# A change to a kernel

A Trainium2 kernel in raw Bass. Each change is traced through the code before it is run; then its result is given, and at the end why.

## The inputs

From the reference program:

~~~python
kernel_name = 'mk_flamingo_gated_d1_seqx_r8_a8e2fe'
~~~

The reference program's inputs, by name, type and shape:

~~~text
x: float32 [4, 256, 256]
ctx_2048: float32 [4, 256, 256]
g_xattn: float32 [1]
g_ffn: float32 [1]
L0_xattn_ln_w: float32 [256]
L0_xattn_ln_b: float32 [256]
L0_xattn_wq: float32 [2048, 256]
L0_xattn_wq_scale: float32 []
L0_xattn_q_in_scale: float32 [256]
L0_xattn_wqx: float32 [2048, 256]
L0_xattn_wqx_scale: float32 []
L0_xattn_qx_in_scale: float32 [256]
L0_xattn_wk: float32 [1024, 256]
L0_xattn_wk_scale: float32 []
L0_xattn_k_in_scale: float32 [256]
L0_xattn_wv: float32 [1024, 256]
L0_xattn_wv_scale: float32 []
L0_xattn_v_in_scale: float32 [256]
L0_xattn_w_kv_x: float32 [2048, 256]
L0_xattn_qln_w: float32 [128]
L0_xattn_qln_b: float32 [128]
L0_xattn_kln_w: float32 [128]
L0_xattn_kln_b: float32 [128]
L0_xattn_qxln_w: float32 [128]
L0_xattn_qxln_b: float32 [128]
L0_xattn_kxln_w: float32 [128]
L0_xattn_kxln_b: float32 [128]
L0_xattn_wproj: float32 [256, 4096]
L0_xattn_proj_w_scale: float32 []
L0_xattn_proj_in_scale: float32 []
L0_xattn_proj_smooth: float32 [4096]
L0_ffn_gate_w: float32 [64, 256]
L0_ffn_gate_up_proj: float32 [64, 256, 192]
L0_ffn_down_proj: float32 [64, 96, 256]
L0_ffn_shared_gate_w: float32 [192, 256]
L0_ffn_shared_up_w: float32 [192, 256]
L0_ffn_shared_down_w: float32 [256, 192]
~~~

## The kernel

This version passes the check below. Parts that the changes do not touch are left out, as marked.

~~~python
import concourse.bass as bass
from concourse import mybir
from contextlib import ExitStack
def flamingo_kernel(nc: bass.Bass, t: dict, out: bass.AP):
    F32 = mybir.dt.float32
    F32R = mybir.dt.float32r
    BF16 = mybir.dt.bfloat16
    U16 = mybir.dt.uint16
    ALU = mybir.AluOpType
    ACT = mybir.ActivationFunctionType
    AX = mybir.AxisListType
    P = 128
    NB, SEQ, H = t["x"].shape
    D = t["L0_xattn_qln_w"].shape[0]
    G = t["L0_xattn_wk"].shape[0] // D
    HPG = t["L0_xattn_wq"].shape[0] // D // G
# ... lines 17 to 19 left out
    HC = H // P
    NTYPE = 2
    EPS = 1e-5
    E, _, I2 = t["L0_ffn_gate_up_proj"].shape
    I = I2 // 2
    SI = t["L0_ffn_shared_gate_w"].shape[0]
    K = 6
    CAP = 64
    NPAIR = E // 2
    RING = 4
    VRING = 5
    XW = H + E + 2
    FP8_MAX = 448.0
    SM_SCALE = float(D) ** -0.5
    assert (NB, SEQ, H, D, G, HPG) == (4, 256, 256, 128, 8, 2)
# ... lines 35 to 38 left out
    with ctx:
        def sb(name, shape, dt=F32, of=attn_mem):
            return of.enter_context(nc.sbuf_tensor(name, shape, dt))
        def sem(name):
            return ctx.enter_context(nc.semaphore(name))
        ident = sb("ident", [P, P], of=ctx)
# ... lines 45 to 51 left out
        x_sb = sb("x_sb", [P, NT, H], of=ctx)
        w_raw = sb("w_raw", [P, 8, H], of=ctx)
# ... lines 54 to 56 left out
        w_up_a = sb("w_up_a", [P, 2, 2, HC, I2], of=ctx)
        w_down_a = sb("w_down_a", [I, 2, 2, H], of=ctx)
        wq0_raw = w_up_a[:, :, :, :, :].rearrange("p u e c j -> p (u e c j)")[:, 0:4 * H].rearrange(
            "p (r h) -> p r h", h=H)
        wp_raw = sb("wp_raw", [P, 2, NTYPE, HPG * D])
        xq = sb("xq", [P, NB, 4, HC, SEQ], F32R)
        ctxT = sb("ctxT", [P, 2, HC, T], F32R)
# ... lines 64 to 67 left out
        wscale = sb("wscale", [P, 4, HC])
        LNW, LNB, INS, QW, KW, SMO = 0, 2, 4, 12, 16, 20
        acc = sb("acc", [P, NT, H])
        yT = acc[:, :, :].rearrange("p (b c) h -> p b c h", b=NB)
        wkvT = sb("wkvT", [P, 2, HC, NTYPE, 4 * P], F32R)
        wqT = sb("wqT", [P, 2, 2, HC, 4 * P], F32R)
        wpT = sb("wpT", [P, 2, 2, NTYPE * HPG, H], F32R)
# ... lines 75 to 107 left out
        def sm(name, shape, dt=F32):
            return sb(name, shape, dt, of=ctx)
        xs = sm("xs", [P, NT, XW])
        gateT = sm("gateT", [P, HC, E])
        nlmax = sm("nlmax", [P, NT])
        lsum = sm("lsum", [P, NT])
        lrec = sm("lrec", [P, NT])
        hxT = sm("hxT", [P, HC, T])
        w_up_b = sm("w_up_b", [P, 2, 2, HC, I2])
        w_down_b = sm("w_down_b", [I, 2, 2, H])
        w_up = [w_up_a[:, 0], w_up_a[:, 1], w_up_b[:, 0], w_up_b[:, 1]]
        w_down = [w_down_a[:, 0], w_down_a[:, 1], w_down_b[:, 0], w_down_b[:, 1]]
        sguT = sm("sguT", [P, HC, 2 * SI])
        sdT = sm("sdT", [SI // 2, 2, H])
        sg_act = sm("sg_act", [P, 2, SI])
        s_up = sm("s_up", [P, 2, SI])
        s_act = sm("s_act", [P, 2, SI])
        s_actT = sm("s_actT", [SI // 2, 2, 2, P])
        lsh = sm("lsh", [P, NT, E])
        lexp = sm("lexp", [P, NT, E])
        top8 = sm("top8", [P, NT, 8])
        marked = sm("marked", [P, NT, E + 2])
        mask = sm("mask", [P, NT // 2, 2, E])
        iota_t = sm("iota_t", [P, T])
        from_end = sm("from_end", [P, T // 2])
        rank = sm("rank", [P, T // 2])
        cand = sm("cand", [P, 2 * CAP])
        firsts = sm("firsts", [E, CAP])
        tok = sm("tok", [E, CAP])
        pick = sm("pick", [E, 2, NPAIR])
        tok_slot = sm("tok_slot", [P, NPAIR])
        idx_all = sm("idx_all", [P, NPAIR], mybir.dt.uint32)
        idx_cur = sm("idx_cur", [P, RING], mybir.dt.uint32)
# ... lines 141 to 147 stand in the diff
        eo = sm("eo", [P, 2, H], F32R)
        onehot = sm("onehot", [P, 2, T], F32R)
        rows_dram = nc.dram_tensor("rows_dram", [T + 1, XW], F32, kind="Internal").ap()
        out_ps = ctx.enter_context(nc.psum_tensor("out_ps", [P, NT, H], F32))
        work_ps = ctx.enter_context(nc.psum_tensor("work_ps", [P, 4, 512], F32))
        vec_loaded = sem("vec_loaded")
        scal_loaded = sem("scal_loaded")
        x_loaded = [sem(f"x_loaded{b}") for b in range(NB)]
        ctx_loaded = sem("ctx_loaded")
        w_loaded = [sem("w_loaded0"), sem("w_loaded1")]
        wq0_loaded = sem("wq0_loaded")
        wp_loaded = sem("wp_loaded")
        memset_done = sem("memset_done")
        const_ready = sem("const_ready")
# ... lines 162 to 205 left out
        wx_loaded = [sem(f"wx_loaded{i}") for i in range(RING)]
# ... lines 207 to 234 left out
        gx_loaded = [sem(f"gx_loaded{i}") for i in range(RING)]
        gxT_filled = sem("gxT_filled")
        gxT_ready = sem("gxT_ready")
        w_slot_ready = sem("w_slot_ready")
        up_done = sem("up_done")
        silu_ready = sem("silu_ready")
        hid_ready = sem("hid_ready")
# ... lines 242 to 244 left out
        eo_hi_ready = sem("eo_hi_ready")
        eo_ready = sem("eo_ready")
        onehot_ready = sem("onehot_ready")
        combined = sem("combined")
# ... lines 249 to 268 left out
        def weight_fills(i, slot):
            j, at = i // 8, i % 8
            nxt = j + 1 < G // 2
            if at == 6 and nxt:
                return [("KV", c, x, j + 1) for c, x in {1: KV_ORDER[0:1], 2: KV_ORDER[1:3], 3: KV_ORDER[3:4]}[slot]]
            if at == 7 and nxt:
                return {2: [("WQ", 0, 2 * j + 2)], 3: [("WQ", 1, 2 * j + 2)]}.get(slot, [])
            if j < G // 2 and at in (0, 2, 3) and slot < 3:
                return [{0: ("WQ", slot - 1, 2 * j + 1), 2: ("WP", slot - 1, 2 * j), 3: ("WP", slot - 1, 2 * j + 1)}[at]]
# ... lines 278 to 286 left out
                names += weight_fills(i, 3)
                names += [("TKs", s0.n)] if s0 and s0.gi == 0 else []
                names += [("O", i - 3)] if i >= 3 else []
                names += [("Vs", s1.a)] if s1 else []
                names += [("TQ", s0.a)] if s0 else []
                names += [("TKx", s0.n)] if s0 and s0.gi == 0 else []
            names += [("O", NSUB - 1)]
            return names
        FILL_AT = {name: i for i, name in enumerate(all_fills())}
        class Fill:
            def __init__(self, *name):
                i = FILL_AT[name]
                self.bank, self.filled, self.free, self.drained = i % 2, i + 1, i // 2, i // 2 + 1
# ... lines 300 to 309 stand in the diff
        def qk_parts(x):
            if x in ("TKs", "TKx"):
                return qk_f[:, 1, :], [kT[:, part, int(x == "TKx"), :, :].rearrange("p a b -> p (a b)")
                                       for part in range(2)]
            return qk_f[:, 0, :], [qT[:, part, int(x == "TX"), :, :].rearrange("p a b -> p (a b)") for part in range(2)]
        VECTORS = [("L0_xattn_ln_w", 0), ("L0_xattn_ln_b", 2), ("L0_xattn_q_in_scale", 4), ("L0_xattn_k_in_scale", 6),
                   ("L0_xattn_v_in_scale", 8), ("L0_xattn_qx_in_scale", 10), ("L0_xattn_proj_smooth", 20),
                   ("L0_xattn_qln_w", 12), ("L0_xattn_qln_b", 13), ("L0_xattn_qxln_w", 14), ("L0_xattn_qxln_b", 15),
                   ("L0_xattn_kln_w", 16), ("L0_xattn_kln_b", 17), ("L0_xattn_kxln_w", 18), ("L0_xattn_kxln_b", 19)]
        def load_vectors(eng, vectors):
            for name, row in vectors:
                n = t[name].shape[0] // P
                eng.dma_start(vec_rows[row:row + n, :], t[name].rearrange("(r p) -> r p", p=P)).then_inc(vec_loaded, 16)
        @block.sync
        def _(sp):
# ... lines 325 to 391 left out
            for u in range(2, RING):
# ... lines 393 to 398 left out
            with sp.Fori(1, NIT) as it:
                for u in range(RING):
                    sp.wait_ge(down_done, it * RING + (u - RING + 1))
                    load_pair(it * RING + u, u)
# ... lines 403 to 408 left out
        def _(pool):
            nc.gpsimd.memset(vec_rows[:, :], 0.0).then_inc(rows_clear, 1)
            nc.gpsimd.memset(ident[:, :], 0.0).then_inc(memset_done, 1)
# ... lines 412 to 414 left out
            for m, fill in ((ident, 1.0), (center, 1.0 - 1.0 / D)):
                nc.gpsimd.affine_select(out=m[:, :], in_=m[:, :], compare_op=ALU.not_equal, fill=fill,
                                        base=0, pattern=[[-1, P]], channel_multiplier=1).then_inc(const_ready, 1)
            def ln_rstd(b):
                pool.wait_ge(var8_ready, b + 1)
                nt = slice(TPB * b, TPB * (b + 1))
# ... lines 421 to 429 left out
            def rstd_of(seq, last, w):
                at = slice(0, 4) if w == 4 else slice(4, 12)
                pool.wait_ge(ss_ready, seq + 1)
                pool.sem_inc(pool_turn, 1)
                nc.gpsimd.tensor_scalar(var8[:, at], ss[:, at], 1.0 / D, EPS, ALU.mult, ALU.add
                                        ).then_inc(pool_chain, 1)
                pool.wait_ge(pool_chain, seq + 1)
                wait(pool, qk_normed, last + 1)
                nc.gpsimd.tensor_tensor(rstd[:, at], var8[:, at], minus_half[:, 0:w], ALU.pow
# ... lines 439 to 443 left out
            def p_norm(s, r):
                pool.wait_ge(rsum_ready, s.m + (r + 1))
                pool.sem_inc(pool_turn, 1)
                for st in range(TPB):
                    ins = nc.gpsimd.tensor_scalar(p_sb[:, r, st, :], p_sb[:, r, st, :], rsum[:, r, st:st + 1], 1.0,
                                                  ALU.mult, ALU.mult)
# ... lines 450 to 457 left out
            def f_pow(b):
                pool.wait_ge(f_var_ready, b + 1)
                nt = slice(TPB * b, TPB * (b + 1))
# ... lines 461 to 464 left out
            for i in range(NSUB + MAXLAG):
# ... lines 466 to 486 left out
                if i == NSUB:
                    pool.wait_ge(qk_normed, 2 * NSUB)
                    nc.gpsimd.memset(xs[:, :, H + E:], -1.0).then_inc(fillers_ready, 1)
# ... lines 490 to 501 left out
            def shared_mult(n):
                pool.wait_ge(shared_silu_ready, n + 1)
                wait(pool, shared_T_filled, n - 1)
                nc.gpsimd.tensor_tensor(s_act[:, n % 2, :], s_up[:, n % 2, :], sg_act[:, n % 2, :],
                                        ALU.mult).then_inc(shared_act_ready, 1)
# ... lines 507 to 510 left out
            def gathers(it, first):
                if not first:
                    for u in range(RING):
                        pool.wait_ge(gx_loaded[u], it * 16)
                        pool.sem_inc(pool_turn, 1)
                    nc.gpsimd.tensor_copy(idx_cur[:, :], idx_all[:, bass.ds(it * RING, RING)]).then_inc(idx_copied, 1)
                    pool.wait_ge(idx_copied, it)
                    pool.sem_inc(pool_turn, 1)
                idx = idx_all if first else idx_cur
                for u in range(RING):
                    if not first:
                        pool.wait_ge(gxT_filled, it * RING + (u - RING + 1))
                        pool.sem_inc(pool_turn, 1)
                        pool.wait_ge(w_slot_ready, it * RING + (u - RING + 1))
                        pool.sem_inc(pool_turn, 1)
                    nc.gpsimd.indirect_dma_start(gx[:, u, :], None, rows_dram[:, :],
# ... lines 527 to 529 left out
            with pool.Fori(1, NIT) as it:
                gathers(it, False)
        @block.scalar
        def _(act):
            def ctx_hi(i):
                act.wait_ge(ctxT_filled, i + 1)
                nc.scalar.activation(ctxT[:, 0, i // 2, (i % 2) * 512:(i % 2 + 1) * 512],
                                     pT_ps[:, i % 2, :, :].rearrange("p a b -> p (a b)"), ACT.Copy
                                     ).then_inc(ctxhi_ready, 1)
            def ln_out(b):
                act.wait_ge(vec_ready, 1)
                act.wait_ge(hT_filled, b + 1)
                for c in range(HC):
                    ins = nc.scalar.activation(yT[:, b, c, :], s_ps[:, b % 2, c, :], ACT.Identity,
                                               scale=vec[:, LNW + c:LNW + c + 1], bias=vec[:, LNB + c:LNB + c + 1])
                ins.then_inc(yT_ready, 1)
            def quant_y(b):
                act.wait_ge(yT_ready, b + 1)
                wait(act, xq_ready, b - 1)
                for ty in range(4):
                    for c in range(HC):
                        ins = nc.scalar.activation(q_y[b % 2][:, ty * HC + c, :], yT[:, b, c, :], ACT.Copy,
                                                   scale=rvec[:, INS + 2 * ty + c:INS + 2 * ty + c + 1])
                ins.then_inc(y_ready, 1)
            def kv_hi(c, x, j):
# ... lines 555 to 560 left out
                if x == 0:
                    nc.scalar.activation(dst[:, 0:256], src[:, 0:256], ACT.Copy, scale=wscale[:, 1, c:c + 1])
                    nc.scalar.activation(dst[:, 256:512], src[:, 256:512], ACT.Copy, scale=wscale[:, 2, c:c + 1]
                                         ).then_inc(whi_ready, 1)
                else:
                    nc.scalar.activation(dst, src, ACT.Copy).then_inc(whi_ready, 1)
            def wq_hi(c, g):
# ... lines 568 to 573 left out
                nc.scalar.activation(dst[:, 0:256], src[:, 0:256], ACT.Copy, scale=wscale[:, 0, c:c + 1])
                nc.scalar.activation(dst[:, 256:512], src[:, 256:512], ACT.Copy, scale=wscale[:, 3, c:c + 1]
# ... lines 576 to 595 left out
            def wp_hi(ty, g):
                f = Fill("WP", ty, g)
                act.wait_ge(aux_filled, f.filled)
                nc.scalar.activation(wpT[:, g % 2, 0, 2 * ty:2 * ty + 2, :].rearrange("p a b -> p (a b)"),
                                     aux_ps[:, f.bank, :], ACT.Copy).then_inc(wphi_ready, 1)
            def weights_hi(i, slot):
                for kind, a, *at in weight_fills(i, slot):
                    {"KV": kv_hi, "WQ": wq_hi, "WP": wp_hi}[kind](a, *at)
            def squares_kv(n, t):
                seq = kv_seq(n, t)
                act.wait_ge(proj_done, seq + 1)
                wait(act, ss_ready, seq)
                nc.scalar.activation(sq[:, 0:4 * D].rearrange("p (a b) -> p a b", a=2), proj_ps[:, :, 0:2 * D],
                                     ACT.Square).then_inc(sq_ready, 1)
            def squares_q(s):
                seq = q_seq(s.a)
                act.wait_ge(proj_done, seq + 1)
                wait(act, ss_ready, seq)
                nc.scalar.activation(sq[:, :].rearrange("p (a b) -> p a b", a=2), proj_ps[:, :, :],
                                     ACT.Square).then_inc(sq_ready, 1)
            def evac_v(n, t):
                at = 2 * n + t
                if at == 3:
                    act.wait_ge(xq_ready, NB)
                if at >= VRING:
                    act.wait_ge(aux_filled, Fill("Vx", 2 * ((at - VRING) // 2) + 1).filled)
                nc.scalar.activation(v_sb[:, at % VRING, :, :, :].rearrange("p y g d -> p y (g d)"),
                                     proj_ps[:, :, 2 * D:4 * D], ACT.Copy).then_inc(v_ready, 1)
            def evac_Tq(s, ty):
# ... lines 625 to 628 left out
                wait(act, qk_lo_ready["TX" if ty == 0 else "TQ"], s.a + ty)
                w = QW + 2 * ty
                nc.scalar.activation(qk_f[:, 0, :], aux_ps[:, f.bank, :],
                                     ACT.Identity, scale=vec[:, w:w + 1], bias=vec[:, w + 1:w + 2]
                                     ).then_inc(aux_free[f.bank], 1)
            def evac_Tk(n, ty):
# ... lines 635 to 638 left out
                wait(act, qk_lo_ready["TKx" if ty == 0 else "TKs"], n + ty)
                w = KW + 2 * ty
                nc.scalar.activation(qk_f[:, 1, :], aux_ps[:, f.bank, :],
                                     ACT.Identity, scale=vec[:, w:w + 1], bias=vec[:, w + 1:w + 2]
                                     ).then_inc(aux_free[f.bank], 1)
            def q_hi(s, ty):
# ... lines 645 to 647 left out
                wait(act, s_ready, s.m - (0 if ty else 2))
                full, (hi, lo) = qk_parts(x)
                nc.scalar.activation(hi, full, ACT.Copy).then_inc(qk_hi_ready[x], 1)
            def k_hi(n, ty):
# ... lines 652 to 654 left out
                wait(act, s_ready, 8 * n - (0 if ty else 2))
                full, (hi, lo) = qk_parts(x)
                nc.scalar.activation(hi, full, ACT.Copy).then_inc(qk_hi_ready[x], 1)
            def exps(s, r):
                act.wait_ge(max_ready, s.m + (r + 1))
                wait(act, pT_filled, s.m + (r - 3))
# ... lines 661 to 665 left out
            def y_of(s, ty):
# ... lines 667 to 670 left out
                wait(act, magic_ready, s.a * 2 + (ty - 1))
                for h in range(HPG):
                    at = SMO + (ty * G + s.g) * HPG + h
                    ins = nc.scalar.activation(y_bf[:, ty, h * SEQ:(h + 1) * SEQ],
                                               aux_ps[:, f.bank, h * SEQ:(h + 1) * SEQ], ACT.Copy,
                                               scale=rvec[:, at:at + 1])
                ins.then_inc(aux_free[f.bank], 1)
            def shared_T(n):
                act.wait_ge(shared_T_filled, n + 1)
                nc.scalar.activation(s_actT[:, n % 2, :, :].rearrange("p a s -> p (a s)"),
                                     work_ps[0:SI // 2, 3, 0:2 * P], ACT.Copy).then_inc(shared_T_ready, 1)
            def evac_fT(i):
                act.wait_ge(fT_filled, i + 1)
                if i == 0:
                    nc.scalar.activation(gateT[:, :, :].rearrange("p c e -> p (c e)"), proj_ps[:, 0, 0:HC * E],
                                         ACT.Copy).then_inc(fT_ready, 1)
                else:
                    nc.scalar.activation(hxT[:, :, (i - 1) * SEQ:i * SEQ],
                                         proj_ps[:, F_BANK[i], :].rearrange("p (c k) -> p c k", c=HC), ACT.Copy
# ... lines 690 to 742 left out
            for i, (dst, src) in enumerate((
                    (sguT[:, 0, :], work_ps[:, 1, 0:2 * SI]), (sguT[:, 1, :], work_ps[:, 2, 0:2 * SI]),
                    (sdT[:, :, :].rearrange("p a h -> p (a h)"), work_ps[0:SI // 2, 3, :]))):
                act.wait_ge(prep_filled, i + 1)
                nc.scalar.activation(dst, src, ACT.Copy).then_inc(prep_ready, 1)
            evac_fT(4)
            act.wait_ge(lsh_ready, 2)
            nc.scalar.activation(lexp[:, NT // 2:, :], lsh[:, NT // 2:, :], ACT.Exp).then_inc(lexp_ready, 1)
            for n in range(NT):
                act.wait_ge(shared_up_done, n + 1)
                wait(act, shared_act_ready, n - 1)
                nc.scalar.activation(s_up[:, n % 2, :], work_ps[:, 1 + n % 2, SI:2 * SI], ACT.Copy)
                nc.scalar.activation(sg_act[:, n % 2, :], work_ps[:, 1 + n % 2, 0:SI], ACT.Silu
                                     ).then_inc(shared_silu_ready, 1)
# ... lines 757 to 784 stand in the diff
            pairs(NIT - 1, "last")
        @block.vector
        def _(dve):
            chain = [0]
            def link(ins):
                chain[0] += 1
                ins.then_inc(dve_chain, 1)
                dve.wait_ge(dve_chain, chain[0])
            def ln_stats(b):
                tiles = range(TPB * b, TPB * (b + 1))
                dve.wait_ge(x_loaded[b], 16)
                for n in tiles:
                    ins = nc.vector.bn_stats(stat[:, n, :], x_sb[:, n, :])
                link(ins)
# ... lines 799 to 801 left out
                nt = slice(TPB * b, TPB * (b + 1))
                nc.vector.tensor_scalar(mv[:, nt, 1], mv[:, nt, 1], 1.0 + EPS, EPS * EPS, ALU.mult, ALU.add
                                        ).then_inc(var8_ready, 1)
            def ln_norm(b):
                dve.wait_ge(rstd8_ready, b + 1)
                for n in range(TPB * b, TPB * (b + 1)):
                    ins = nc.vector.tensor_scalar(h_sb[:, n, :], x_sb[:, n, :], mv[:, n, 0:1], rs8[:, n:n + 1],
                                                  ALU.subtract, ALU.mult)
                ins.then_inc(h_ready, 1)
            def vectors():
                dve.wait_ge(vec_filled, 1)
                link(nc.vector.tensor_copy(vec[:, :], proj_ps[:, 0, 0:52]))
                link(nc.vector.tensor_scalar(vec[:, QW:QW + 4], vec[:, QW:QW + 4], SM_SCALE, None, ALU.mult))
                nc.vector.reciprocal(rvec[:, INS:INS + 8], vec[:, INS:INS + 8])
                nc.vector.reciprocal(rvec[:, SMO:SMO + 32], vec[:, SMO:SMO + 32]).then_inc(vec_ready, 1)
            def weight_scales():
                dve.wait_ge(scal_loaded, 16 * len(SCALARS))
                for i in range(4):
                    ins = nc.vector.tensor_scalar(wscale[:, i, :], vec[:, INS + 2 * i:INS + 2 * i + 2],
                                                  scal[:, i:i + 1], None, ALU.mult)
                ins.then_inc(wscale_ready, 1)
            def quant_exponents(b):
                y, mg = q_y[b % 2], q_mg[b % 2]
                dve.wait_ge(y_ready, b + 1)
                wait(dve, xq_ready, b - 1)
                link(nc.vector.tensor_scalar(y, y, FP8_MAX, -FP8_MAX, ALU.min, ALU.max))
                link(nc.vector.tensor_scalar(mg.bitcast(U16), y.bitcast(U16), 0x7F80, None, ALU.bitwise_and))
            def quant_round(b):
                y, mg = q_y[b % 2], q_mg[b % 2]
                link(nc.vector.tensor_scalar(mg, mg, 2.0 ** -6, 24.0, ALU.max, ALU.mult))
# ... lines 832 to 837 left out
            def ctx_lo(i):
                dve.wait_ge(ctxhi_ready, i + 1)
                c, part = i // 2, slice((i % 2) * 512, (i % 2 + 1) * 512)
# ... lines 841 to 844 left out
            def kv_lo(c, x, j):
# ... lines 846 to 850 left out
                if x == 0:
                    for a, ty in ((0, 1), (256, 2)):
                        ins = nc.vector.scalar_tensor_tensor(lo[:, a:a + 256], src[:, a:a + 256], wscale[:, ty, c:c + 1],
                                                             hi[:, a:a + 256], ALU.mult, ALU.subtract)
# ... lines 855 to 857 left out
            def wq_lo(c, g):
# ... lines 859 to 863 left out
                for a, ty in ((0, 0), (256, 3)):
                    ins = nc.vector.scalar_tensor_tensor(lo[:, a:a + 256], src[:, a:a + 256], wscale[:, ty, c:c + 1],
                                                         hi[:, a:a + 256], ALU.mult, ALU.subtract)
# ... lines 867 to 886 left out
            def wp_lo(ty, g):
                f = Fill("WP", ty, g)
                dve.wait_ge(wphi_ready, WP_COUNT["WP", ty, g])
                blk = slice(2 * ty, 2 * ty + 2)
# ... lines 891 to 894 left out
            def weights_lo(i, slot):
                for kind, a, *at in weight_fills(i, slot):
                    {"KV": kv_lo, "WQ": wq_lo, "WP": wp_lo}[kind](a, *at)
# ... lines 898 to 901 left out
            def scaled_kv(n, t):
# ... lines 903 to 906 left out
                nc.vector.tensor_tensor(
# ... lines 908 to 910 left out
                    ALU.mult).then_inc(qk_normed, 1)
            def scaled_q(s):
# ... lines 913 to 915 left out
                nc.vector.tensor_tensor(
# ... lines 917 to 919 left out
                    ALU.mult).then_inc(qk_normed, 1)
# ... lines 921 to 936 left out
            def magic(s, ty):
                f = Fill("Vx" if ty else "Vs", s.a)
                dve.wait_ge(aux_free[f.bank], f.drained)
                wait(dve, catq_ready, s.a * 4 + 2 * (ty - 1))
# ... lines 941 to 946 left out
                nc.vector.tensor_scalar(mg_bf[:, ty, :], mg_bf[:, ty, :], 2.0 ** -6, 24.0, ALU.max, ALU.mult
# ... lines 948 to 960 left out
            def x1_stats(b):
                tiles = range(TPB * b, TPB * (b + 1))
                for n in tiles:
                    nc.vector.scalar_tensor_tensor(x_sb[:, n, :], acc[:, n, :], gate[:, 1:2], x_sb[:, n, :],
                                                   ALU.mult, ALU.add).then_inc(x1_ready, 1)
# ... lines 966 to 972 left out
                nt = slice(TPB * b, TPB * (b + 1))
                nc.vector.tensor_scalar_add(f_mv[:, nt, 1], f_mv[:, nt, 1], EPS).then_inc(f_var_ready, 1)
            def x1_norm(b):
                dve.wait_ge(f_rstd_ready, b + 1)
                for n in range(TPB * b, TPB * (b + 1)):
                    ins = nc.vector.tensor_scalar(xs[:, n, 0:H], x_sb[:, n, :], f_mv[:, n, 0:1], f_rstd[:, n:n + 1],
                                                  ALU.subtract, ALU.mult)
                ins.then_inc(hx_ready, 1)
            logits = proj_ps[:, 1, :].rearrange("p (n e) -> p n e", e=E)
            scores_v = xs[:, :, H:H + E]
# ... lines 983 to 989 left out
            def choose(i, lo, hi):
# ... lines 991 to 993 left out
                nc.vector.tensor_tensor(scores_v[:, lo:hi, :], lexp[:, lo:hi, :],
                                        lrec[:, lo:hi].unsqueeze(2).to_broadcast([P, hi - lo, E]), ALU.mult
# ... lines 996 to 1002 left out
                for n in range(lo, hi):
                    ins = nc.vector.match_replace(marked[:, n, :], top8[:, n, :], xs[:, n, H:], -2.0)
# ... lines 1005 to 1015 left out
            for i in range(NSUB + MAXLAG):
# ... lines 1017 to 1071 left out
                if i == NSUB - 4:
                    dve.wait_ge(gate_ready, 1)
                    link(nc.vector.tensor_scalar(gate[:, 1:2], gate[:, 0:1], scal[:, 4:5], scal[:, 5:6],
                                                 ALU.mult, ALU.mult))
# ... lines 1076 to 1090 left out
            link(nc.vector.tensor_tensor(rank[:, :], work_ps[:, 0, :], from_end[:, :], ALU.mult))
            def first_ones(dst, src):
                for r in range(CAP // 8):
                    ins = nc.vector.max(dst[:, 8 * r:8 * r + 8], src)
                    link(ins)
                    if r < CAP // 8 - 1:
                        link(nc.vector.match_replace(src, dst[:, 8 * r:8 * r + 8], src, 0.0))
            first_ones(cand[:, 0:CAP], rank[:, :])
            dve.sem_inc(halves_ready, 1)
            dve.wait_ge(upper_moved, 1)
            link(nc.vector.tensor_scalar(cand[0:E, CAP:2 * CAP], work_ps[0:E, 0, 0:CAP], float(T // 2), 0.0,
                                         ALU.subtract, ALU.max))
            first_ones(firsts, cand[0:E, :])
            nc.vector.tensor_scalar(tok[:, :], firsts[:, :], -1.0, float(T), ALU.mult, ALU.add).then_inc(tok_ready, 1)
            dve.wait_ge(slots_done, 1)
            nc.vector.tensor_copy(idx_all[:, :], work_ps[:, 0, 0:NPAIR]).then_inc(idx_ready, 1)
            nc.vector.tensor_copy(tok_slot[:, :], work_ps[:, 0, 0:NPAIR]).then_inc(idx_ready, 1)
            dve.wait_ge(idx_ready, 2)
            dve.wait_ge(f_const_ready, 4)
            def take_scores(it, i, u):
# ... lines 1111 to 1146 stand in the diff
            pairs(NIT - 1, "last")
            dve.wait_ge(gate_ready, 2)
            dve.wait_ge(combined, NPAIR)
            for n in range(NT):
                nc.vector.scalar_tensor_tensor(x_sb[:, n, :], out_ps[:, n, :], gate[:, 2:3], x_sb[:, n, :],
                                               ALU.mult, ALU.add).then_inc(x2_ready, 1)
        @block.tensor
        def _(pe):
            pe.wait_ge(const_ready, 2)
            def transpose_h(b):
                pe.wait_ge(h_ready, b + 1)
                wait(pe, yT_ready, b - 1)
                for c in range(HC):
                    for tt in range(TPB):
                        ins = nc.tensor.transpose(s_ps[:, b % 2, c, tt * P:(tt + 1) * P],
                                                  h_sb[:, TPB * b + tt, c * P:(c + 1) * P], ident[:, :])
                ins.then_inc(hT_filled, 1)
            def transpose_ctx(i):
                pe.wait_ge(ctx_loaded, 16)
                wait(pe, ctx_ready, i - 1)
                for j in range(4):
                    ins = nc.tensor.transpose(pT_ps[:, i % 2, j // 2, (j % 2) * P:(j % 2 + 1) * P],
                                              ctx_raw[:, (i % 2) * 4 + j, (i // 2) * P:(i // 2 + 1) * P], ident[:, :])
                ins.then_inc(ctxT_filled, 1)
            def center_or_turn(dst, blocks, c, centered):
                for j in range(4):
# ... lines 1173 to 1175 left out
                    else:
                        ins = nc.tensor.transpose(dst[:, j * P:(j + 1) * P], blk, ident[:, :])
                ins.then_inc(aux_filled, 1)
            def fill_kv(c, x, j):
                f = Fill("KV", c, x, j)
                pe.wait_ge(w_loaded[x], 64 * j + 32 if x == 1 or j == 0 else 64 * j)
                wait(pe, aux_free[f.bank], f.free)
                center_or_turn(aux_ps[:, f.bank, :], w_raw[:, 4 * x:4 * x + 4, :], c, 2)
            def fill_wq(c, g):
# ... lines 1185 to 1189 left out
                wait(pe, aux_free[f.bank], f.free)
# ... lines 1191 to 1193 left out
            nc.tensor.transpose(proj_ps[:, 0, 0:P], vec_rows[:, :], ident[:, :]).then_inc(vec_filled, 1)
# ... lines 1195 to 1204 left out
            def wait_drained(*names):
                for bank in range(2):
                    last = max((Fill(*n).drained for n in names if Fill(*n).bank == bank), default=0)
                    wait(pe, aux_free[bank], last)
            def project_kv(n, t):
# ... lines 1210 to 1215 left out
                wait(pe, qk_normed, seq)
                wait(pe, v_ready, 2 * n + t)
                for ty in range(2):
                    for c in range(HC):
                        for part in range(2):
                            nc.tensor.matmul(proj_ps[:, 0, ty * 256:(ty + 1) * 256],
                                             xq[:, b, 1 + ty, c, t * P:(t + 1) * P],
                                             wkvT[:, part, c, 0, ty * 256:(ty + 1) * 256],
                                             start=(c == 0 and part == 0), stop=(c == HC - 1 and part == 1))
                if seq == 0:
                    pe.wait_ge(ctx_ready, 4)
                tok = slice(b * SEQ + t * P, b * SEQ + (t + 1) * P)
                terms = [(c, a, w) for c in range(HC) for a, w in ((0, 0), (0, 1), (1, 0))]
# ... lines 1229 to 1232 left out
            def project_q(s):
# ... lines 1234 to 1236 left out
                wait(pe, qk_normed, seq)
                wait(pe, v_ready, min(s.a + 2, 2 * NU))
                for t in range(TPB):
                    for x in range(2):
                        for c in range(HC):
                            for part in range(2):
                                ins = nc.tensor.matmul(proj_ps[:, t, x * 256:(x + 1) * 256],
                                                       xq[:, s.b, 3 * x, c, t * P:(t + 1) * P],
                                                       wqT[:, s.gi, part, c, x * 256:(x + 1) * 256],
                                                       start=(c == 0 and part == 0), stop=(c == HC - 1 and part == 1))
                ins.then_inc(proj_done, 1)
            def fill_Tq(s, ty):
# ... lines 1249 to 1251 left out
                for h in range(HPG):
                    for t in range(TPB):
                        at = (2 * ty + h) * D
                        ins = nc.tensor.transpose(aux_ps[:, f.bank, h * SEQ + t * P:h * SEQ + (t + 1) * P],
                                                  q_tok[:, t, at:at + D], ident[:, :])
                ins.then_inc(aux_filled, 1)
            def fill_Tk(n, ty):
# ... lines 1259 to 1261 left out
                for gi in range(2):
                    for t in range(TPB):
                        at = (2 * ty + gi) * D
                        ins = nc.tensor.transpose(aux_ps[:, f.bank, gi * SEQ + t * P:gi * SEQ + (t + 1) * P],
                                                  k_tok[:, t, at:at + D], ident[:, :])
                ins.then_inc(aux_filled, 1)
            def pe_free(f):
                wait(pe, aux_free[f.bank], f.free)
            def scores(s, k):
# ... lines 1271 to 1275 left out
                wait(pe, exp_done, s.m + (k - 1))
# ... lines 1277 to 1281 left out
            def fill_pT(s, r):
                pe.wait_ge(p_ready, s.m + (r + 1))
                wait(pe, pT_ready, s.m + (r - 1))
                for tt in range(TPB):
                    for st in range(TPB):
                        ins = nc.tensor.transpose(pT_ps[:, r % 2, tt, st * P:(st + 1) * P],
                                                  p_sb[:, r, st, tt * P:(tt + 1) * P], ident[:, :])
# ... lines 1289 to 1297 left out
            def fill_op(s):
# ... lines 1299 to 1303 left out
                for tt in range(TPB):
                    for blk in range(NTYPE * HPG):
                        for part in range(2):
                            ins = nc.tensor.matmul(aux_ps[:, f.bank, tt * H:(tt + 1) * H],
# ... lines 1308 to 1312 left out
            def fill_wp(ty, g):
# ... lines 1314 to 1316 left out
                for h in range(HPG):
                    for o in range(2):
                        ins = nc.tensor.transpose(aux_ps[:, f.bank, h * H + o * P:h * H + (o + 1) * P],
                                                  wp_raw[:, o, ty, h * D:(h + 1) * D], ident[:, :])
                ins.then_inc(aux_filled, 1)
            def fill_weights(i, slot):
                for kind, a, *at in weight_fills(i, slot):
                    {"KV": fill_kv, "WQ": fill_wq, "WP": fill_wp}[kind](a, *at)
            def fill_fT(i):
                if i == 0:
# ... lines 1327 to 1329 left out
                    for c in range(HC):
                        ins = nc.tensor.transpose(proj_ps[:, 0, c * E:(c + 1) * E], gate_raw[:, c * P:(c + 1) * P],
                                                  ident[0:E, 0:E])
                else:
# ... lines 1334 to 1336 left out
                    for c in range(HC):
                        for tt in range(TPB):
                            ins = nc.tensor.transpose(proj_ps[:, F_BANK[i], c * SEQ + tt * P:c * SEQ + (tt + 1) * P],
                                                      xs[:, TPB * (i - 1) + tt, c * P:(c + 1) * P], ident[:, :])
                ins.then_inc(fT_filled, 1)
            def router_logits(b):
                pe.wait_ge(fT_ready, b + 2)
                for n in range(TPB * b, TPB * (b + 1)):
                    for c in range(HC):
                        ins = nc.tensor.matmul(proj_ps[:, 1, n * E:(n + 1) * E], hxT[:, c, n * P:(n + 1) * P],
                                               gateT[:, c, :], start=(c == 0), stop=(c == HC - 1))
# ... lines 1348 to 1396 left out
            def keep_clock(n):
                for i in range(n):
                    nc.tensor.transpose(out_ps[:, NT - 1, (i % 2) * P:(i % 2 + 1) * P], ident[:, :], ident[:, :])
# ... lines 1400 to 1405 left out
            for c in range(HC):
                for a in range(4):
                    ins = nc.tensor.transpose(work_ps[:, 1 + c, a * (SI // 2):(a + 1) * (SI // 2)],
                                              shared_raw[:, a, c * P:(c + 1) * P], ident[0:SI // 2, 0:SI // 2])
                ins.then_inc(prep_filled, 1)
            for a in range(2):
                for o in range(HC):
                    ins = nc.tensor.transpose(work_ps[0:SI // 2, 3, a * H + o * P:a * H + (o + 1) * P],
                                              sdown_raw[:, o, a * (SI // 2):(a + 1) * (SI // 2)], ident[:, :])
# ... lines 1415 to 1419 left out
            def shared_up(n):
                pe.wait_ge(prep_ready, 2 + n % 2)
                wait(pe, shared_silu_ready, n - 1)
                for c in range(HC):
                    ins = nc.tensor.matmul(work_ps[:, 1 + n % 2, 0:2 * SI], hxT[:, c, n * P:(n + 1) * P],
                                           sguT[:, c, :], start=(c == 0), stop=(c == HC - 1))
                ins.then_inc(shared_up_done, 1)
            def shared_transpose(n):
                pe.wait_ge(shared_act_ready, n + 1)
                wait(pe, shared_T_ready, n)
                for a in range(2):
                    ins = nc.tensor.transpose(work_ps[0:SI // 2, 3, a * P:(a + 1) * P],
                                              s_act[:, n % 2, a * (SI // 2):(a + 1) * (SI // 2)], ident[:, :])
# ... lines 1433 to 1441 left out
            for j in range(NT // 2):
                ins = nc.tensor.transpose(work_ps[:, 0, j * P:(j + 1) * P],
                                          mask[:, j, :, :].rearrange("p a e -> p (a e)"), ident[:, :])
            ins.then_inc(maskT_filled, 1)
            for n in range(NT):
                if n == 5:
                    pe.wait_ge(halves_ready, 1)
                    nc.tensor.matmul(work_ps[0:E, 0, 0:CAP], ident[:, E:2 * E], cand[:, 0:CAP], start=True, stop=True
                                     ).then_inc(upper_moved, 1)
                shared_transpose(n)
                if n + 2 < NT:
                    shared_up(n + 2)
                shared_down(n)
            pe.wait_ge(tok_ready, 1)
            pe.wait_ge(f_const_ready, 3)
            for e in range(2):
                ins = nc.tensor.matmul(work_ps[e * CAP:(e + 1) * CAP, 0, 0:NPAIR], tok[:, :], pick[:, e, :],
                                       start=True, stop=True)
            ins.then_inc(slots_done, 1)
            for i in range(30):
# ... lines 1462 to 1479 stand in the diff
            def combine(u, part):
                for n in range(NT):
                    ins = nc.tensor.matmul(out_ps[:, n, :], onehot[:, u % 2, n * P:(n + 1) * P], eo[:, part, :],
                                           start=False, stop=False, skip_group_check=True)
                if part == 1:
                    ins.then_inc(combined, 1)
            def transpose_hid(i):
                pe.wait_ge(hid_ready, i + 1)
                wait(pe, hidT_ready, i)
                nc.tensor.transpose(work_ps[0:I, 2, 0:P], hid[:, :], ident[:, :]).then_inc(hidT_filled, 1)
            def down(i, u):
                pe.wait_ge(hidT_ready, i + 1)
                wait(pe, eo_ready, i)
                for e in range(2):
# ... lines 1494 to 1525 stand in the diff
    import concourse.bacc as _bacc
    from concourse import mybir as _mybir
    from concourse.bass_utils import run_bass_kernel_spmd as _run
    nc = _bacc.Bacc("TRN2", target_bir_lowering=False, num_devices=1)
    arrays, args = {}, {}
    for name in sorted(inputs):
        a = _np.ascontiguousarray(inputs[name])
        if a.ndim == 0:
            a = a.reshape(1)
        arrays[f"in_{name}"] = a
        args[name] = nc.dram_tensor(f"in_{name}", a.shape, _mybir.dt.from_np(a.dtype), kind="ExternalInput").ap()
    out = nc.dram_tensor("out_0", _OUT, _mybir.dt.float32, kind="ExternalOutput").ap()
    flamingo_kernel(nc, args, out)
    r = _run(nc, [arrays], core_ids=[0])
    return r.results[0]["out_0"]
~~~

## The check

Each version is built for the chip and then run in the instruction-level simulator with its race detector on. The run must end, and the outputs must be finite and agree with the reference within bounds. A version can fail by a data race, a semaphore race, a deadlock, NaN or inf, wrong values, a read of memory that it has not written, or a refusal by the build. The simulator fills memory that was never written with NaN and refuses most reads of bytes that still belong to an earlier tile. The race detector takes semaphore waits and drains, with what follows from them, as order. Queue order serves between TensorE's matmuls and transposes, except in the row-tile case below; on another engine it does not order a compute instruction's write after an earlier compute instruction's read, whatever the distance. It also counts as data races, when nothing orders them, two engines on one PSUM bank and 32-partition quadrant, reads included; two matmuls from different row tiles of one tiling mode into one bank and quadrant; and two Pool instructions in which different Q7 cores both read or both write the same 16 partitions, the cores being counted from each operand's start partition. A wait on an engine's compute instruction covers its earlier compute instructions. Most reads of SBUF or PSUM bytes last written under another tensor's name are refused, padding included.

## Change 1, to the kernel above

~~~diff
--- before.py
+++ after.py
@@ -141,7 +141,7 @@
         zero_row = sm("zero_row", [1, XW])
         gx = sm("gx", [P, RING, XW])
         gxT = sm("gxT", [P, 2, HC, P])
-        w_slot = sm("w_slot", [P, 2])
+        w_slot = sm("w_slot", [P, RING])
         silu_g = sm("silu_g", [P, I])
         hid = sm("hid", [P, I])
         hidT = sm("hidT", [I, P])
@@ -300,10 +300,12 @@
         def wait(eng, s, value):
             if not (isinstance(value, int) and value <= 0):
                 eng.wait_ge(s, value)
-        def pair_slots(it, kind):
-            for u in range(RING + (kind == "last")):
-                yield (it * RING + u, u % RING, not (kind == "first" and u == 0), u < RING,
-                       not (kind == "last" and u >= RING - 1))
+        SCATTERED = ()
+        def scattered(u, kind):
+            return u in SCATTERED and kind != "last"
+        def kept(it, u, kind):
+            before = it * (RING - len(SCATTERED))
+            return before + (u if kind == "last" or u < 0 else sum(v not in SCATTERED for v in range(u)))
         NIT = NPAIR // RING
         F_BANK = [0, 1, 0, 0, 0]
         block = ctx.enter_context(nc.Block())
@@ -757,28 +759,34 @@
                 if n >= 1:
                     shared_T(n - 1)
             shared_T(NT - 1)
-            def eo_hi(i, u):
+            def eo_hi(it, u, kind):
+                i = it * RING + u
                 act.wait_ge(down_done, i + 1)
-                wait(act, combined, i)
-                nc.scalar.activation(eo[:, 0, :], work_ps[:, 3, 0:H], ACT.Copy, scale=w_slot[:, u % 2:u % 2 + 1]
+                wait(act, combined, kept(it, u, kind))
+                nc.scalar.activation(eo[:, 0, :], work_ps[:, 3, 0:H], ACT.Copy, scale=w_slot[:, u:u + 1]
                                      ).then_inc(eo_hi_ready, 1)
             def evac_gxT(i, u):
                 act.wait_ge(gxT_filled, i + 1)
                 wait(act, up_done, i - 1)
-                nc.scalar.activation(gxT[:, u % 2, :, :].rearrange("p c s -> p (c s)"), work_ps[:, 0, 0:HC * P],
+                half = slice(u % 2 * HC * P, (u % 2 + 1) * HC * P)
+                nc.scalar.activation(gxT[:, u % 2, :, :].rearrange("p c s -> p (c s)"), work_ps[:, 0, half],
                                      ACT.Copy).then_inc(gxT_ready, 1)
-            def silus(i):
+            def silus(i, u):
                 act.wait_ge(up_done, i + 1)
-                nc.scalar.activation(silu_g[:, :], work_ps[:, 1, 0:I], ACT.Silu).then_inc(silu_ready, 1)
+                wait(act, hid_ready, i)
+                at = u % 2 * I2
+                nc.scalar.activation(silu_g[:, :], work_ps[:, 1, at:at + I], ACT.Silu).then_inc(silu_ready, 1)
             def pairs(it, kind):
-                for i, u, prev, cur, nxt in pair_slots(it, kind):
-                    if prev:
-                        eo_hi(i - 1, u - 1)
-                    if nxt:
-                        evac_gxT(i + 1, u + 1)
-                    if cur:
-                        silus(i)
+                for u in range(RING):
+                    i = it * RING + u
+                    if not (kind == "last" and u == RING - 1):
+                        silus(i + 1, u + 1)
+                    if not (kind == "last" and u >= RING - 2):
+                        evac_gxT(i + 2, u + 2)
+                    eo_hi(it, u, kind)
             evac_gxT(0, 0)
+            evac_gxT(1, 1)
+            silus(0, 0)
             pairs(0, "first")
             with act.Fori(1, NIT - 1) as it:
                 pairs(it, "mid")
@@ -1111,36 +1119,42 @@
                 dve.wait_ge(gx_loaded[u], it * 16 + 16)
                 for e in range(2):
                     half = slice(e * CAP, (e + 1) * CAP)
-                    ins = nc.vector.tensor_scalar(w_slot[half, u % 2:u % 2 + 1],
+                    ins = nc.vector.tensor_scalar(w_slot[half, u:u + 1],
                                                   gx[half, u, :][:, bass.ds(i * 2 + (H + e), 1)],
                                                   1.0, None, ALU.mult)
                 ins.then_inc(w_slot_ready, 1)
-            def eo_lo(i, u):
-                dve.wait_ge(eo_hi_ready, i + 1)
-                nc.vector.scalar_tensor_tensor(eo[:, 1, :], work_ps[:, 3, 0:H], w_slot[:, u % 2:u % 2 + 1],
+            def eo_lo(it, u, kind):
+                dve.wait_ge(eo_hi_ready, kept(it, u, kind) + 1)
+                nc.vector.scalar_tensor_tensor(eo[:, 1, :], work_ps[:, 3, 0:H], w_slot[:, u:u + 1],
                                                eo[:, 0, :].bitcast(F32), ALU.mult, ALU.subtract).then_inc(eo_ready, 1)
-            def build_onehot(i, u):
-                wait(dve, combined, i - 1)
+            def build_onehot(it, u, kind):
+                wait(dve, combined, kept(it, u - 1, kind))
+                i = it * RING + u
                 nc.vector.tensor_scalar(onehot[:, u % 2, :], iota_t[:, :], tok_slot[:, bass.ds(i, 1)], None,
                                         ALU.is_equal).then_inc(onehot_ready, 1)
-            def gated(i):
+            def gated(i, u):
                 dve.wait_ge(silu_ready, i + 1)
                 wait(dve, hidT_filled, i)
-                nc.vector.tensor_tensor(hid[:, :], work_ps[:, 1, I:2 * I], silu_g[:, :], ALU.mult
+                at = u % 2 * I2
+                nc.vector.tensor_tensor(hid[:, :], work_ps[:, 1, at + I:at + 2 * I], silu_g[:, :], ALU.mult
                                         ).then_inc(hid_ready, 1)
             def evac_hidT(i):
                 dve.wait_ge(hidT_filled, i + 1)
                 wait(dve, down_done, i)
                 nc.vector.tensor_copy(hidT[:, :], work_ps[0:I, 2, 0:P]).then_inc(hidT_ready, 1)
             def pairs(it, kind):
-                for i, u, prev, cur, nxt in pair_slots(it, kind):
-                    if prev:
-                        eo_lo(i - 1, u - 1)
-                    if cur:
-                        take_scores(it, i, u)
-                        gated(i)
-                        evac_hidT(i)
-                        build_onehot(i, u)
+                for u in range(RING):
+                    i = it * RING + u
+                    if not (kind == "last" and u >= RING - 2):
+                        take_scores(it + (u + 2) // RING, i + 2, (u + 2) % RING)
+                    evac_hidT(i)
+                    if not (kind == "last" and u == RING - 1):
+                        gated(i + 1, u + 1)
+                    build_onehot(it, u, kind)
+                    eo_lo(it, u, kind)
+            take_scores(0, 0, 0)
+            take_scores(0, 1, 1)
+            gated(0, 0)
             pairs(0, "first")
             with dve.Fori(1, NIT - 1) as it:
                 pairs(it, "mid")
@@ -1462,18 +1476,20 @@
                 nc.tensor.transpose(work_ps[:, 3, (i % 4) * P:(i % 4 + 1) * P], ident[:, :], ident[:, :])
             def transpose_gx(it, i, u):
                 pe.wait_ge(gx_loaded[u], it * 16 + 16)
-                wait(pe, gxT_ready, i)
+                wait(pe, gxT_ready, i - 1)
+                at = u % 2 * HC * P
                 for c in range(HC):
-                    ins = nc.tensor.transpose(work_ps[:, 0, c * P:(c + 1) * P], gx[:, u, c * P:(c + 1) * P],
+                    ins = nc.tensor.transpose(work_ps[:, 0, at + c * P:at + (c + 1) * P], gx[:, u, c * P:(c + 1) * P],
                                               ident[:, :])
                 ins.then_inc(gxT_filled, 1)
             def up(it, i, u):
                 pe.wait_ge(gxT_ready, i + 1)
                 pe.wait_ge(wx_loaded[u], it * 32 + 32)
-                wait(pe, hid_ready, i)
+                wait(pe, hid_ready, i - 1)
+                at = u % 2 * I2
                 for e in range(2):
                     for c in range(HC):
-                        ins = nc.tensor.matmul(work_ps[e * CAP:(e + 1) * CAP, 1, 0:I2],
+                        ins = nc.tensor.matmul(work_ps[e * CAP:(e + 1) * CAP, 1, at:at + I2],
                                                gxT[:, u % 2, c, e * CAP:(e + 1) * CAP], w_up[u][:, e, c, :],
                                                start=(c == 0), stop=(c == HC - 1))
                 ins.then_inc(up_done, 1)
@@ -1494,32 +1510,36 @@
                     ins = nc.tensor.matmul(work_ps[e * CAP:(e + 1) * CAP, 3, 0:H], hidT[:, e * CAP:(e + 1) * CAP],
                                            w_down[u][:, e, :], start=True, stop=True)
                 ins.then_inc(down_done, 1)
+            def combine_pair(it, u, kind):
+                pe.wait_ge(eo_hi_ready, kept(it, u, kind) + 1)
+                pe.wait_ge(onehot_ready, kept(it, u, kind) + 1)
+                combine(u, 0)
+                pe.wait_ge(eo_ready, it * RING + (u + 1))
+                combine(u, 1)
             def pairs(it, kind):
-                for i, u, prev, cur, nxt in pair_slots(it, kind):
-                    if nxt:
-                        transpose_gx(it + 1 if u == RING - 1 else it, i + 1, (u + 1) % RING)
-                    if cur:
-                        up(it, i, u)
-                    if not prev:
-                        for k in range(8):
-                            nc.tensor.transpose(work_ps[:, 3, (k % 4) * P:(k % 4 + 1) * P], ident[:, :], ident[:, :])
-                    if prev:
-                        pe.wait_ge(eo_hi_ready, i)
-                        pe.wait_ge(onehot_ready, i)
-                        combine(u + 1, 0)
-                    if cur:
-                        transpose_hid(i)
-                    if prev:
-                        pe.wait_ge(eo_ready, i)
-                        combine(u + 1, 1)
-                    if cur:
-                        down(i, u)
+                for u in range(RING):
+                    i = it * RING + u
+                    transpose_hid(i)
+                    if not (kind == "last" and u == RING - 1):
+                        up(it + (u + 1) // RING, i + 1, (u + 1) % RING)
+                    if not (kind == "last" and u >= RING - 2):
+                        transpose_gx(it + (u + 2) // RING, i + 2, (u + 2) % RING)
+                    if u == 0 and kind != "first":
+                        combine_pair(it - 1, RING - 1, "mid")
+                    elif u > 0 and not scattered(u - 1, kind):
+                        combine_pair(it, u - 1, kind)
+                    down(i, u)
             pe.wait_ge(idx_ready, 2)
             transpose_gx(0, 0, 0)
+            transpose_gx(0, 1, 1)
+            up(0, 0, 0)
+            for k in range(8):
+                nc.tensor.transpose(work_ps[:, 3, (k % 4) * P:(k % 4 + 1) * P], ident[:, :], ident[:, :])
             pairs(0, "first")
             with pe.Fori(1, NIT - 1) as it:
                 pairs(it, "mid")
             pairs(NIT - 1, "last")
+            combine_pair(NIT - 1, RING - 1, "last")
 _OUT = (4, 256, 256)
 def kernel(**inputs):
     import numpy as _np
~~~

### Trace

1. Hunks in the diff's order.
 - `w_slot` grows from [P, 2] to [P, RING], 8 bytes more per partition.
 - `pair_slots` goes; `SCATTERED = ()`, `scattered` and `kept` come in.
 - ACT: `eo_hi` waits `combined` by `kept` and reads column u. `evac_gxT` reads a half of `work_ps` bank 0. `silus` reads a half of bank 1 and gains a `hid_ready` wait. The loop is reordered, with prologue evac 0, evac 1, silus 0.
 - DVE: `take_scores` runs two pairs ahead and `gated` one ahead. `eo_lo` and `build_onehot` use `kept`.
 - PE: `transpose_gx` writes half u%2 of bank 0 and waits `gxT_ready` i-1. `up` writes half u%2 of bank 1 and waits `hid_ready` i-1. `combine_pair` is new, the loop is reordered, and the prologue is gx 0, gx 1, up 0, 8 dummy transposes. One `combine_pair` is added at the end.

2. Values of `kept`. With SCATTERED empty, `before = it*4`, and the rest is u, or -1 for `u < 0`. So `kept(it,u)` is 4*it+u. For it=0, u=0, `eo_hi` waits `combined` 0 (skipped). For it=0, u=3 it waits 3. For it=1, u=0, `combine_pair(it - 1, 3, "mid")` gives 4*it-1, so it waits `eo_hi_ready` 4*it. `build_onehot` waits `combined` at i-1, so pair i-2, the last reader of onehot[u%2], is done. The counts agree with the old ones.

3. Can the new order deadlock? Prologue: PE does gx 0, gx 1, then up 0 on `gxT_ready` 1. ACT does evac 0, evac 1, silus 0 on `up_done` 1. DVE does scores 0, scores 1, gated 0 on `silu_ready` 1.
 Trip 0: PE transpose_hid(0) has `hid_ready` 1; up(1) needs `gxT_ready` 2, given by evac 1; gx(2) waits `gxT_ready` 1. ACT silus(1) needs `up_done` 2 and `hid_ready` 1; evac(2) needs `gxT_filled` 3. DVE evac_hidT(0) needs `hidT_filled` 1, then gated(1) needs `silu_ready` 2. PE down(0) needs `hidT_ready` 1, and eo_hi(0) follows on `down_done` 1.
 Trip 1: combine_pair(0) needs `eo_hi_ready` 1, `onehot_ready` 1 and `eo_ready` 1; down(1) needs `eo_ready` 1. Everything is supplied.
 At u=2, PE gx(4) needs `gx_loaded[0]` 32. The Pool gather for it=1, u=0 needs `gxT_filled` 1 and `w_slot_ready` 1, both long met. up(4) at u=3 needs `wx_loaded[0]` 64, whose load needs `down_done` 1. No cycle appears.
 Last trip: at u=3 there is no silus, evac, up or gx; down(15 for RING*NIT = 16, in general NPAIR-1) runs, and the trailing `combine_pair` brings `combined` to NPAIR.

4. SBUF reuse. `gxT[:, u%2]` is rewritten by evac(i+2) after `up_done` i+1, so up(i) has read it. `silu_g` is rewritten by silus(i+1) after `hid_ready` i+1, so gated(i) is done. `hid` is rewritten by gated(i+1) after `hidT_filled` i+1. `hidT` is rewritten after `down_done` i.
 For `w_slot`, take_scores(i+2) reuses the column of pair i-2. DVE already waited for `eo_hi_ready` i in eo_lo(i-1); that eo_hi(i-1) waited `combined` i-1, and combine_pair(i-2) waited `eo_ready` i-1. Both old readers, eo_hi(i-2) and eo_lo(i-2), are therefore ordered through semaphores, not by queue alone.
 `eo` parts 0 and 1 are rewritten only after `combined` covers the previous pair.

5. Bank 1 now holds two pairs in its halves. Can PE write one half while ACT or DVE reads the other? `up` alone waits only `hid_ready` i-1. In the loop, though, up(i+1) follows `transpose_hid(i)`, which does `pe.wait_ge(hid_ready, i + 1)`. So gated(i), and silus(i) before it, are complete. The next readers wait `up_done` i+2. silus(i+1) and gated(i) are ordered through `hid_ready`, and up(0) has no loop reader before it. That line keeps bank 1 clean.

6. Bank 0 in the steady state. `transpose_gx` i+2 waits by itself only for `gxT_ready` i+1, which leaves evac(i+1) open. But up(i+1) stands before it in the loop and does `pe.wait_ge(gxT_ready, i + 1)` with its own index, which is `gxT_ready` i+2. So evac(i+1) is complete before gx(i+2) writes. In a middle trip, i=5: up(6) waits 7, evac(6) is done, gx(7) writes. Ordered.

7. Bank 0 in the prologue. Here gx 1 comes before any `up`:
 `transpose_gx(0, 0, 0)` writes `work_ps[:, 0, 0:256]` and raises `gxT_filled` to 1.
 `transpose_gx(0, 1, 1)` waits `gx_loaded[1]` 16 and `wait(pe, gxT_ready, i - 1)` with i=1. That value is 0, and `wait` drops values `<= 0`. It then writes `work_ps[:, 0, 256:512]`.
 ACT's `evac_gxT(0, 0)` waits `gxT_filled` 1 and reads `work_ps[:, 0, 0:256]` on all 128 partitions.
 One index of `work_ps` is 512 fp32, which is 2 KiB, so both halves are one bank, and all four quadrants are shared.

8. Does anything else order evac 0 and gx 1? `gx_loaded[1]` comes from the first Pool gathers, which with `first` true take no waits on `gxT_filled`, and nothing printed ties them to ACT's copy. `idx_ready` 2 is earlier than both. evac 0 waits only for the first fill; it does not wait for 2. The old code had `wait(pe, gxT_ready, i)`, which for i=1 demanded evac 0; that wait is the one removed. The Trainium skill's PSUM page states that a TensorE write and a ScalarE read in the same bank and quadrant collide even at disjoint columns. So the disjoint halves do not help.

9. Remaining places. The 8 dummy transposes write bank 3 before down(0), with no pair reader yet. `work_ps` bank 2 is still single and guarded by `hidT_ready`. Operand kinds are unchanged: ACT and DVE read fp32 PSUM with a [P,1] scalar. Each matmul output of 256 columns stays in one bank. `start=True` for one half of bank 1 clears bits for the whole bank, but the other half's group is already complete, so no sum is lost.

10. Weighing. Deadlock, counts, SBUF reuse and values all hold on the printed lines. The one fault is the unordered pair in bank 0, PE writing gx 1 against ACT evacuating gx 0, once in the prologue. The missing order does not depend on any loop value, so the race detector should report a PSUM bank conflict there, ahead of any wrong value.

Verdict before the run: it fails with a data race (chance of passing: 7 in 100).

### Result

The version failed with a data race.

~~~text
PsumBankConflict: PSUM bank conflict (core 0): PE WRITE(work_ps) and the earlier Activation READ(work_ps) both use PSUM bank 4, partitions 0-31, and nothing orders them: the earlier instruction is Activation instruction #842 and engine PE is only synchronized with Activation instructions through #841.
Prior Instruction I-3411 : ACT Activation wait:S[gxT_filled]>=1 out=[dt.float32@gxT_set:[[512, 128], [1, 256]]] in=[dt.float32@work_ps_set:[[2048, 128], [1, 256]], 0, 1, 0] func=ActivationFunctionType.Copy  update:S[gxT_ready]++1
Current Instruction I-11148 :  PE Matmult wait:S[gx_loaded1]>=16 out=[dt.float32@work_ps_set+256:[[2048, 128], [1, 128]]] in=[dt.float32@ident_set:[[128, 128], [1, 128]], dt.float32@gx_set+322:[[1288, 128], [1, 128]]] start_tensor_calc=True stop_tensor_calc=True is_transpose=True tile_size=(128, 128) tile_position=(0, 0) 
~~~

## Trying a fix

Step 7 found it: PsumBankConflict on bank 4 (`work_ps` index 0), I-11148 being gx 1, I-3411 `evac_gxT(0, 0)`, Activation #842, with PE synchronized through #841. `transpose_gx` must wait for `gxT_ready` i; `up` has the same shortened wait, but `transpose_hid` covers it.

~~~diff
--- before.py
+++ after.py
@@ -1477,5 +1477,5 @@
             def transpose_gx(it, i, u):
                 pe.wait_ge(gx_loaded[u], it * 16 + 16)
-                wait(pe, gxT_ready, i - 1)
+                wait(pe, gxT_ready, i)
                 at = u % 2 * HC * P
                 for c in range(HC):
~~~

With i=1 the wait becomes `gxT_ready` 1, so evac 0 ends before gx 1 writes. ACT issues evac 0 on `gxT_filled` 1 alone, so no cycle arises. In the loop `up(i+1)` already demands the count that gx(i+2) now asks for, so nothing new is awaited. Banks 1 to 3 look ordered by steps 5 and 9; the residual risk is a fault in left-out lines that the first message hid. Chance of passing: 90 in 100.

The patched version passed the check.

The passing run confirms that the one restored wait cures the fault, and the check finds no second fault behind it; the patched version was not run on a chip. The patch gives up the overlap of gx 1 with evac 0 in the prologue. In the loop it adds no order, since `up(i+1)` already waits for the same count. The shortened `hid_ready` wait in `up` needs no mending, being covered by the wait in `transpose_hid`, as step 5 found.

## Why change 1 failed

The deciding rule is that two engines may not be in one bank and quadrant unordered, reads included. It stands in the check's text and on the Trainium skill's PSUM page, by which colliding readers mostly get wrong data. Before the change, `wait(pe, gxT_ready, i)` protected these lines. A chip would be harmed whenever the two overlap in time (not run).

The trace in hindsight. The verdict before the run was right. Steps 7 and 8 decided it: the dropped wait at i = 1, then one bank for both halves. Step 3 is false in "down(15 for RING*NIT = 16": the message's gx offset 322 is `XW = H + E + 2`, so E = 64, NPAIR = 32, NIT = 8, and the last is down(31). The deadlock argument does not depend on it. Step 8 rests partly on the left-out end of `gathers`; the message settles that doubt. The patched version's run without a deadlock also fits step 3's order of events.

To carry over. When a PSUM buffer is split into halves of one bank that share a quadrant, a write to one half still has to be ordered against another engine's access to the other half. If the reuse wait is loosened, check at every place that another wait gives that order, the prologue included, where the loosened wait can drop to zero.
